# A change to a kernel

A Trainium2 kernel in raw Bass for eight cores. Each change is traced through the code before it is run; then its result is given, and at the end why.

## The inputs

From the reference program:

~~~python
kernel_name = 'mk_seq_postln_d1_jaxref_1024_dd55cb'
def setup_inputs(seed: int = 0):
    np.random.seed(seed)
    _w = jnp.asarray
    def _L0_attn_setup():
        import jax, jax.numpy as jnp
        import numpy as np
        B, S, HID = (2, 2048, 1024)
        NH, NKV, D = (16, 4, 64)
        SCALE = 1.0 / np.sqrt(D).astype(np.float32)
        SOFTCAP = 30.0
        WINDOW = 1024
        NEG = -1e+30
        key = jax.random.key(seed)
        kx, kq, kk, kv, ko = jax.random.split(key, 5)
        std = 0.02
        return {'x': jax.random.normal(kx, (B, S, HID), jnp.float32), 'Wq': jax.random.normal(kq, (NH * D, HID), jnp.float32) * std, 'Wk': jax.random.normal(kk, (NKV * D, HID), jnp.float32) * std, 'Wv': jax.random.normal(kv, (NKV * D, HID), jnp.float32) * std, 'Wo': jax.random.normal(ko, (HID, NH * D), jnp.float32) * std}
    _L0_attn_in = _L0_attn_setup()
    def _L0_ffn_setup():
        import jax, jax.numpy as jnp
        import numpy as np
        EPS = 1e-05
        def _quantize(W):
            gamma = jnp.mean(jnp.abs(W))
            return jnp.clip(jnp.round(W / (gamma + EPS)), -1.0, 1.0)
        key = jax.random.key(seed)
        k_x, k_w1, k_b1, k_w2, k_b2 = jax.random.split(key, 5)
        n_embd = 1024
        d_ff = 4 * n_embd
        B, S = (4, 4096)
        bound1 = 1.0 / np.sqrt(n_embd)
        bound2 = 1.0 / np.sqrt(d_ff)
        x = jax.random.normal(k_x, (B, S, n_embd), dtype=jnp.float32)
        W1 = jax.random.uniform(k_w1, (d_ff, n_embd), jnp.float32, -bound1, bound1)
        b1 = jax.random.uniform(k_b1, (d_ff,), jnp.float32, -bound1, bound1)
        W2 = jax.random.uniform(k_w2, (n_embd, d_ff), jnp.float32, -bound2, bound2)
        b2 = jax.random.uniform(k_b2, (n_embd,), jnp.float32, -bound2, bound2)
        return {'x': x, 'W1': W1, 'b1': b1, 'W2': W2, 'b2': b2}
    _L0_ffn_in = _L0_ffn_setup()
    _d = {
        "L0_attn_x": _L0_attn_in["x"],
        "L0_attn_Wq": _L0_attn_in["Wq"],
        "L0_attn_Wk": _L0_attn_in["Wk"],
        "L0_attn_Wv": _L0_attn_in["Wv"],
        "L0_attn_Wo": _L0_attn_in["Wo"],
        "L0_ffn_W1": _L0_ffn_in["W1"],
        "L0_ffn_b1": _L0_ffn_in["b1"],
        "L0_ffn_W2": _L0_ffn_in["W2"],
        "L0_ffn_b2": _L0_ffn_in["b2"],
    }
    _x0 = _d["L0_attn_x"]
    _d["L0_attn_x"] = jax.random.normal(jax.random.fold_in(jax.random.key(seed), 1), (4, 4096, 1024), dtype=_x0.dtype)
    del _x0
    return _d
~~~

## The kernel

This version passes the check below. Parts that the changes do not touch are left out, as marked.

~~~python
import numpy as np
import ml_dtypes
from contextlib import ExitStack
import concourse.bass as bass
import concourse.mybir as mybir
from concourse.bass_utils import run_bass_kernel_spmd
F32 = mybir.dt.float32
BF16 = mybir.dt.bfloat16
FP8 = mybir.dt.float8e4
AF = mybir.ActivationFunctionType
ALU = mybir.AluOpType
AX = mybir.AxisListType
NEG = -1.0e30
ROUND = 12582912.0
B, S, DM = 4, 4096, 1024
NH, NKV, HD = 16, 4, 64
WINDOW = 1024
QTOK = 2048
CTX = 3072
DCH = DM // 128
NCB = CTX // 512
NBLK = QTOK // 512
NREL = 9
CTXCH = CTX // 128
DFF = 4096
NFC = DFF // 128
EPS = 1e-5
QCNT = float(DM * DFF)
# ... lines 29 to 35 stand in the diff
def spread(slots, first, per, items):
    for n, item in enumerate(items):
        slots[first + int(n / per)].append(item)
def f1_items(k):
    return [("f1", k, fc) for fc in range(NFC)]
def f2_items(k, lo, hi):
    return [("f2", k, dc * 4 + q) for dc in range(lo, hi) for q in range(4)]
def wo_items(k):
    return [("wo", k, hc) for hc in range(DCH)]
def k_item(cb, p):
    return ("k", cb, p)
def v_items(cb):
    return [("v", cb, 0), ("v", cb, 1)]
def q_items(cb, half):
    return [("q", cb, half * 4 + j) for j in range(4)]
def unit(u):
    blk, rest = divmod(u, 8)
    p, j = divmod(rest, 4)
    return blk, p, blk * 4 + j
PROLOGUE = (q_items(2, 0) + [("k", 0, 0), ("s", 0, 0), ("s", 1, 0)] + v_items(0)
# ... lines 56 to 63 stand in the diff
    spread(fill, 3, 1.63,
           [k_item(0, 1), k_item(1, 1), k_item(2, 1)] + q_items(2, 1)
# ... lines 66 to 82 stand in the diff
    late = (f1_items(2)[:6] + [("st2", 1, 0), ("st2", 1, 1)] + f1_items(2)[6:]
            + f2_items(2, 0, 1) + wo_items(3) + f2_items(2, 1, 4)
# ... lines 85 to 122 stand in the diff
    groups, scalar_n, vector_n = {}, 0, 0
    order = [(item, "v") for item in PROLOGUE if item[0] != "s"]
    for c in range(NSLOT):
        for pos, item in enumerate(FILL[c]):
            few = len(FILL[c]) < 3
            order.append((item, "s" if item[0] == "f1" and pos in (0, 2) and not few else "v"))
    n = 0
    for item, who in order:
        if item[0] == "f2" and item[2] % 4:
            groups[item] = groups[(item[0], item[1], item[2] // 4 * 4)]
            continue
        if who == "s":
            scalar_n += 1
            groups[item] = (n, "s", scalar_n)
# ... lines 137 to 141 left out
GROUP = group_table()
BY_INDEX = {v[0]: v for v in GROUP.values()}
def tile_table():
    tiles, last = {}, []
    for c in range(NSLOT):
        for kind, k, j in FILL[c]:
            if kind == "wo":
                key = ("wo", k, j)
            elif kind == "f1":
                key = ("f1", k, j // 2)
            elif kind == "f2":
                key = ("f2", k, j // 2)
            else:
                continue
            if key not in tiles:
                tiles[key] = len(last)
                last.append(0)
# ... lines 159 to 165 stand in the diff
    loads = []
    for i in range(NPASS):
        loads.append((AUX_AT[("gamma", i - 4, 0)] if i >= 4 else -1, "gamma", i, 0))
        loads.append((QUANT_AT[max(i - 3, 0)], "quant", i, 0))
    for (kind, k, t), m in TILES.items():
        key = at[TILE_LAST[m - NRING]] if m >= NRING else free
# ... lines 172 to 185 stand in the diff
def build_nc():
    nc = bass.Bass("TRN2", target_bir_lowering=False)
    xP = nc.dram_tensor("xP", [NCB, 128, DCH * 512], F32, kind="ExternalInput").ap()
    wqP = nc.dram_tensor("wqP", [2, 128, DCH * 512], F32, kind="ExternalInput").ap()
    wkP = nc.dram_tensor("wkP", [128, DCH * 256], F32, kind="ExternalInput").ap()
    wvP = nc.dram_tensor("wvP", [128, DCH * 256], F32, kind="ExternalInput").ap()
    woP = nc.dram_tensor("woP", [DCH, 128, DCH * 128], F32, kind="ExternalInput").ap()
    w1P = nc.dram_tensor("w1P", [32, 128, 1024], F32, kind="ExternalInput").ap()
    w2P = nc.dram_tensor("w2P", [32, 128, 1024], F32, kind="ExternalInput").ap()
    b1c = nc.dram_tensor("b1c", [128, NFC], F32, kind="ExternalInput").ap()
    b2c = nc.dram_tensor("b2c", [128, DCH], F32, kind="ExternalInput").ap()
    trimask = nc.dram_tensor("trimask", [128, 1024], BF16, kind="ExternalInput").ap()
    identin = nc.dram_tensor("identin", [128, 128], BF16, kind="ExternalInput").ap()
    validrep = nc.dram_tensor("validrep", [128, CTXCH * 64], BF16, kind="ExternalInput").ap()
    outP = nc.dram_tensor("outP", [NBLK, 128, DCH * 512], F32, kind="ExternalOutput").ap()
# ... lines 201 to 204 left out
    with es:
        sem = {name: es.enter_context(nc.semaphore(name)) for name in SEMS}
        sb = lambda name, shape, dt: es.enter_context(nc.sbuf_tensor(name, shape, dt))
# ... lines 208 to 218 left out
        lim = sb("lim", [128, 2], F32)
        nlim = sb("nlim", [128, 2], F32)
# ... lines 221 to 224 left out
        QT = sb("QT", [128, NBLK * DCH * 512], BF16)
        QT_r = QT[:].rearrange("p (b c q) -> p b c q", b=NBLK, c=DCH)
# ... lines 227 to 229 left out
        x2a = sb("x2a", [128, DCH * 512], F32)
        mean1 = sb("mean1", [128, 512], F32)
        rstd1 = sb("rstd1", [128, 512], F32)
        mean2 = sb("mean2", [128, 512], F32)
# ... lines 234 to 236 left out
        qld = [sb(f"qld{i}", [128, 1024], F32) for i in range(3)]
        qout = [sb(f"qout{i}", [128, 1024], BF16) for i in range(NQO)]
        with ExitStack() as early:
            sbe = lambda name, shape, dt: early.enter_context(nc.sbuf_tensor(name, shape, dt))
            qin = [sbe(f"qin{i}", [128, 1024], F32) for i in range(4)]
            xb2 = sbe("xb2", [128, DCH * 512], BF16)
            wq_h1 = sbe("wq_h1", [128, DCH * 512], BF16)
            xb1 = sbe("xb1", [128, DCH * 512], BF16)
            xb0 = sbe("xb0", [128, DCH * 512], BF16)
            wq_h0 = sbe("wq_h0", [128, DCH * 512], BF16)
            wk_bf = sbe("wk_bf", [128, DCH * 256], BF16)
            wv_bf = sbe("wv_bf", [128, DCH * 256], BF16)
            xb3 = sbe("xb3", [128, DCH * 512], BF16)
            xb = [xb0, xb1, xb2, xb3]
            wq_h = [wq_h0, wq_h1]
        x2b_t = sb("x2b_t", [128, DCH * 512], F32)
        hT = sb("hT", [128, NFC * 512], BF16)
        ring = [sb(f"ring{i}", [128, 1024], BF16) for i in range(NRING)]
        sq1 = sb("sq1", [128, DCH * 512], BF16)
        sq2 = sb("sq2", [128, DCH * 512], BF16)
        x2 = [x2a, x2b_t]
        ring8 = [r[:].bitcast(FP8) for r in ring]
        spsP = [ps(f"spsP{i}", [128, 1024]) for i in range(2)]
# ... lines 260 to 266 stand in the diff
            return ring8[TILES[tile] % NRING][:, fc_or_dc * 128:(fc_or_dc + 1) * 128]
        def p_sync(sync):
            def load_tile(kind, k, t):
                m = TILES[(kind, k, t)]
                if m >= NRING:
                    sync.wait_ge(sem["g"], TILE_LAST[m - NRING] + 1)
                else:
                    sync.wait_ge(sem["g"], max(g_done(("k", 5, 1)), g_done(("q", 5, 3))))
                if kind == "wo" and k == 0:
                    sync.wait_ge(sem["wos"], 16 * DCH)
                if kind == "wo":
                    dst, src = ring[m % NRING][:, :], wob[t]
                else:
                    item = t if kind == "f1" else 16 + t
                    if k == 0:
                        for n in (2 * item, 2 * item + 1):
                            sync.wait_ge(sem[f"qout{n % NQO}"], 16 * (n // NQO + 1))
                    dst, src = ring8[m % NRING][:, :], (w1q if kind == "f1" else w2q)[t]
                sync.dma_start(dst, src).then_inc(sem[f"w{m % NRING}"], 16)
            def x_load(k):
                if k >= 2:
                    sync.wait_ge(sem[f"ost{k % 2}"], 16 * (k // 2))
                if k == 1:
                    sync.wait_ge(sem["q1red"], NPASS)
                sync.dma_start(x2[k % 2][:, :], xP[k + 2]).then_inc(sem[f"xl{k % 2}"], 16)
            def gamma_load(i):
                if i >= 4:
                    sync.wait_ge(sem["q1red"], i - 3)
                src = w1P[i] if i < 32 else w2P[i - 32]
# ... lines 296 to 306 stand in the diff
            sync.dma_start(b2_sb[:, :], b2c).then_inc(sem["bl"], 16)
            sync.wait_ge(sem["gwk"], 16)
            sync.dma_start(vrep[:, :], validrep).then_inc(sem["vrl"], 16)
            sync.wait_ge(sem["xb2"], 16)
            for _, kind, a, b in sync_order():
                if kind == "gamma":
                    gamma_load(a)
                elif kind == "quant":
                    quant_load(a)
                elif kind == "x":
# ... lines 317 to 329 stand in the diff
                ins.then_inc(sem["gch"], 1)
                ch[0] += 1
                gpsimd.wait_ge(sem["gch"], ch[0])
            def xb_load(cb):
                buf, count = xbuf_of[cb]
                if cb == 4:
                    gpsimd.wait_ge(sem["g"], g_done(("k", 0, 1)))
                    gpsimd.wait_ge(sem["q1red"], 6)
                elif cb == 5:
                    gpsimd.wait_ge(sem["g"], g_done(("k", 1, 1)))
# ... lines 340 to 346 stand in the diff
            xb_load(1)
            gpsimd.dma_start(wq_h[1][:, :], wqP[1]).then_inc(sem["gwq1"], 16)
# ... lines 349 to 363 stand in the diff
                gpsimd.tensor_scalar(qout[i % NQO][:, :], q, -ROUND, 1.0, ALU.add, ALU.mult
                                     ).then_inc(sem["q2cmp"], 1)
                gpsimd.wait_ge(sem["q2cmp"], i + 1)
                dst = (w1q if i < 32 else w2q)[(i % 32) // 2][:, (i % 2) * 1024:(i % 2 + 1) * 1024]
                gpsimd.dma_start(dst, qout[i % NQO][:, :]).then_inc(sem[f"qout{i % NQO}"], 16)
            def ln1_center(k):
                gpsimd.wait_ge(sem["gd"], GROUP[("st1", k, 0)][2])
                xk = x2[k % 2]
                for dc in range(DCH):
# ... lines 373 to 403 stand in the diff
                if n >= 2:
                    _, who, count = BY_INDEX[n - 2]
                    tensor.wait_ge(sem["ga" if who == "s" else "gd"], count)
                return gps[n % 2]
            def evacuated(item):
                _, who, count = GROUP[item]
# ... lines 410 to 416 stand in the diff
                tensor.wait_ge(sem[f"w{m % NRING}"], 16 * (m // NRING + 1))
            def proj_k(cb, p):
                x = have_x(cb)
                tensor.wait_ge(sem["gwk"], 16)
                out = bank(("k", cb, p))
                for dc in range(DCH):
                    mm = tensor.matmul(out[:, :], wk_bf[:, dc * 256 + p * 128: dc * 256 + p * 128 + 128],
                                       x[:, dc * 512:(dc + 1) * 512],
                                       start=(dc == 0), stop=(dc == DCH - 1))
                mm.then_inc(sem["g"], 1)
            def proj_v(cb, h):
                x = have_x(cb)
                tensor.wait_ge(sem["gwv"], 16)
                out = bank(("v", cb, h))
                for t in range(2):
                    tc = 2 * h + t
                    for dc in range(DCH):
                        mm = tensor.matmul(out[:, t * 256:(t + 1) * 256],
                                           x[:, dc * 512 + tc * 128: dc * 512 + tc * 128 + 128],
                                           wv_bf[:, dc * 256:(dc + 1) * 256],
                                           start=(dc == 0), stop=(dc == DCH - 1))
                mm.then_inc(sem["g"], 1)
            def proj_q(cb, ch):
                x = have_x(cb)
# ... lines 441 to 446 stand in the diff
                                       start=(dc == 0), stop=(dc == DCH - 1))
                mm.then_inc(sem["g"], 1)
            def wo(k, hc):
                tile_in(("wo", k, hc))
                if hc == 0:
                    tensor.wait_ge(sem["normd"], 8 * (k + 1))
                w = ring[TILES[("wo", k, hc)] % NRING]
                out = bank(("wo", k, hc))
                for jc in range(DCH):
                    mm = tensor.matmul(out[:, :], w[:, jc * 128:(jc + 1) * 128], QT_r[:, k, jc, :],
                                       start=(jc == 0), stop=(jc == DCH - 1))
                mm.then_inc(sem["g"], 1)
            def gamma_sums(w):
                tensor.wait_ge(sem["gpart"], w + 1)
                out = bank(("gam", w, 0))
# ... lines 462 to 468 stand in the diff
                    tensor.wait_ge(s, DCH * k + dc + 1)
                    rhs = QT_r[:, k, dc, :] if which == 0 else sq[:, dc * 512:(dc + 1) * 512]
                    mm = tensor.matmul(out[:, :], ones_bf[:, :], rhs,
                                       start=(dc == 0), stop=(dc == DCH - 1))
                mm.then_inc(sem["g"], 1)
            def ffn1(k, fc):
                tile = ("f1", k, fc // 2)
                tile_in(tile)
                out = bank(("f1", k, fc))
                for dc in range(DCH):
                    if fc == 0:
                        tensor.wait_ge(sem["x2b"], DCH * k + dc + 1)
                    mm = tensor.matmul(out[:, :], weight(tile, (fc % 2) * 8 + dc), QT_r[:, k, dc, :],
                                       start=(dc == 0), stop=(dc == DCH - 1))
                mm.then_inc(sem["g"], 1)
            def ffn2(k, j):
# ... lines 485 to 487 left out
                if j == 0:
                    evacuated(("f1", k, NFC - 1))
                    evacuated(("f1", k, NFC - 2))
                out = bank(("f2", k, dc * 4)) if q == 0 else gps[GROUP[("f2", k, j)][0] % 2]
# ... lines 492 to 498 left out
            def item(it):
                kind, k, j = it
                if kind == "k":
                    proj_k(k, j)
                elif kind == "v":
                    proj_v(k, j)
                elif kind == "q":
                    proj_q(k, j)
                elif kind == "wo":
                    wo(k, j)
                elif kind == "gam":
                    gamma_sums(k)
                elif kind == "f1":
                    ffn1(k, j)
                elif kind == "f2":
# ... lines 514 to 516 left out
            def scores(T):
# ... lines 518 to 529 left out
                for par in range(2):
                    base = par * 64
                    mm = tensor.matmul(
                        out[:, par * 512:(par + 1) * 512],
                        KT[base:base + 64, p * CTX + ca * 128: p * CTX + ca * 128 + 128],
                        QT_r[base:base + 64, blk, p * 4:(p + 1) * 4, q0:q0 + 128],
# ... lines 536 to 567 left out
                mm.then_inc(sem["pv"], 1)
            tensor.wait_ge(sem["consts"], 1)
            tensor.wait_ge(sem["lds"], 16 * 2)
            early = 0
            for it in PROLOGUE:
                if it[0] == "s":
                    scores(it[1])
                    early += 1
                else:
                    item(it)
            tensor.wait_ge(sem["vrl"], 16)
            for c in range(NSLOT):
                if c + 1 < NCHUNK:
# ... lines 581 to 593 stand in the diff
                _, k, fc = it
                n = GROUP[it][0]
                scalar.wait_ge(sem["bl"], 16 * 2)
# ... lines 597 to 602 stand in the diff
            def tanh(T):
                scalar.wait_ge(sem["score"], T + 1)
                if T % 3 == 0 and T >= 3:
                    scalar.wait_ge(sem["expd"], T // 3)
                scalar.activation(Tst[:, (T % 3) * 1024:(T % 3 + 1) * 1024], spsP[T % 2][:, :],
                                  AF.Tanh, scale=1.0 / 240.0).then_inc(sem["tanh"], 1)
            scalar.wait_ge(sem["consts"], 1)
            for c in range(NSLOT):
                if c < NCHUNK:
                    for T in range(3 * c, 3 * c + 3):
                        tanh(T)
                if c >= 1 and len(FILL[c - 1]) > 2 and GROUP[FILL[c - 1][2]][1] == "s":
                    relu(FILL[c - 1][2])
                if c < NCHUNK:
                    scalar.wait_ge(sem["tanh"], 3 * c + 3)
                    if c >= 2:
                        scalar.wait_ge(sem["pv"], c - 1)
                    scalar.activation(Pst[c % 2][:, :], Tst[:, :], AF.Exp, bias=cm30[:, :],
# ... lines 621 to 626 stand in the diff
            ch = [0]
            def chain(ins):
                ins.then_inc(sem["vch"], 1)
                ch[0] += 1
                vector.wait_ge(sem["vch"], ch[0])
            cq = [0]
            def normalize(u):
                blk, p, qt = unit(u)
                q0 = (qt % 4) * 128
                vector.wait_ge(sem["pv"], 3 * (u + 1))
                vector.reciprocal(den_sb[:, 0:256], pvD[:, 0:256])
                chain(vector.reciprocal(den_sb[:, 256:512], pvD[:, 256:512]))
                vector.tensor_tensor(
                    QT_r[:, qt // 4, p * 4:(p + 1) * 4, q0:q0 + 128],
                    pvO[:].rearrange("p (c q) -> p c q", c=4),
                    den_sb[:].rearrange("p (c q) -> p c q", c=4), ALU.mult
                ).then_inc(sem["normd"], 1)
            def gamma_reduce(i):
                vector.wait_ge(sem[f"qin{i % 4}"], 16 * (i // 4 + 1))
                vector.tensor_reduce(
                    qred[:, (i % 32) * 8:(i % 32) * 8 + 8], qin[i % 4][:].rearrange("p (a x) -> p a x", a=8),
                    AX.X, ALU.add, apply_absolute_value=True).then_inc(sem["q1red"], 1)
            def gamma_parts(w):
                vector.wait_ge(sem["q1red"], 32 * (w + 1))
                vector.tensor_reduce(
                    gpart[:, w * 16:(w + 1) * 16],
                    qred[:, :].rearrange("p (a x) -> p a x", a=16),
                    AX.X, ALU.add).then_inc(sem["gpart"], 1)
            def thresholds(w):
                chain(vector.tensor_scalar(lim[:, w:w + 1], gsum[:, w:w + 1], 1.0 / QCNT, EPS,
                                           ALU.mult, ALU.add))
                vector.tensor_single_scalar(nlim[:, w:w + 1], lim[:, w:w + 1], -1.0, ALU.mult)
                vector.reciprocal(inv[:, w:w + 1], lim[:, w:w + 1]).then_inc(sem["thr"], 1)
            def cast1(k, dc):
                xk = x2[k % 2]
# ... lines 662 to 670 stand in the diff
                vector.wait_ge(sem["gd"], GROUP[("f2", k, dc * 4)][2])
                chain(vector.tensor_copy(QT_r[:, k, dc, :], xk[:, c]))
                vector.tensor_tensor(sq2[:, c], QT_r[:, k, dc, :], QT_r[:, k, dc, :], ALU.mult
# ... lines 674 to 679 stand in the diff
                c = slice(dc * 512, (dc + 1) * 512)
# ... lines 681 to 688 stand in the diff
                if k < 3:
# ... lines 690 to 698 stand in the diff
                kind, k, j = it
                n = GROUP[it][0]
                src = gps[n % 2]
                if kind == "f2" and j % 4 != 3:
                    return
                vector.wait_ge(sem["g"], n + 1)
                if kind == "k":
                    vector.tensor_copy(KT[:, j * CTX + k * 512: j * CTX + k * 512 + 512], src[:, :]
                                       ).then_inc(sem["gd"], 1)
                elif kind == "v":
                    vector.tensor_copy(Vv[:, (k * 4 + 2 * j) * 256: (k * 4 + 2 * j) * 256 + 512],
                                       src[:, :]).then_inc(sem["gd"], 1)
# ... lines 711 to 718 stand in the diff
                    vector.tensor_reduce(
                        gsum[:, k:k + 1], src[:, 0:16], AX.X, ALU.add).then_inc(sem["gd"], 1)
                    vector.wait_ge(sem["gd"], GROUP[it][2])
                elif kind == "f1":
                    vector.wait_ge(sem["bl"], 16 * 2)
                    vector.tensor_scalar(hT[:, j * 512:(j + 1) * 512], src[:, :],
                                         b1_sb[:, j:j + 1], 0.0, ALU.add, ALU.max
                                         ).then_inc(sem["gd"], 1)
# ... lines 727 to 732 stand in the diff
                else:
                    mean = mean1 if kind == "st1" else mean2
                    if j == 0:
                        if kind == "st2" and k >= 1:
                            vector.wait_ge(sem["ln2o"], DCH * k)
                        vector.tensor_single_scalar(mean[:, :], src[:, :], 1.0 / DM, ALU.mult
                                                    ).then_inc(sem["gd"], 1)
                        vector.wait_ge(sem["gd"], GROUP[it][2])
                    else:
                        m = SQRT_OF[(kind, k)]
                        if m >= 1:
                            vector.wait_ge(sem["rs1"], sum(1 for key, o in SQRT_OF.items()
                                                           if o < m and key[0] == "st1"))
                            vector.wait_ge(sem["rs2"], sum(1 for key, o in SQRT_OF.items()
                                                           if o < m and key[0] == "st2"))
                        chain(vector.tensor_tensor(var_sb[:, :], mean[:, :], mean[:, :], ALU.mult))
                        vector.scalar_tensor_tensor(var_sb[:, :], src[:, :], 1.0 / DM, var_sb[:, :],
                                                    ALU.mult, ALU.subtract).then_inc(sem["gd"], 1)
                        vector.wait_ge(sem["gd"], GROUP[it][2])
                        vector.tensor_scalar(var_sb[:, :], var_sb[:, :], 0.0, EPS, ALU.max, ALU.add
                                             ).then_inc(sem["var"], 1)
            def side_work(task):
                kind, k, j = task
                if kind == "gamma":
                    gamma_reduce(k)
                elif kind == "thr":
                    thresholds(k)
                elif kind == "rstd1":
                    rstd_1(k)
                elif kind == "cast1":
# ... lines 763 to 773 stand in the diff
            for c in range(NSLOT):
# ... lines 775 to 780 stand in the diff
                first = 1 if c % 3 == 2 and AUX[c] and AUX[c][0][0] == "gamma" else 0
                for task in AUX[c][:first]:
                    side_work(task)
                if c % 3 == 2 and c < NCHUNK:
                    normalize(c // 3)
                for it in FILL[c][2:]:
# ... lines 787 to 793 stand in the diff
            blk.tensor(p_tensor)
            blk.vector(p_vector)
            blk.scalar(p_scalar)
    return nc
_NC = None
def _get_nc():
    global _NC
    if _NC is None:
        _NC = build_nc()
    return _NC
def _rows(a, lead):
    return a.reshape(lead, 128, -1).transpose(1, 0, 2)
def _host_inputs(inputs):
# ... lines 807 to 833 left out
    m0 = np.where(u <= qi, NEG, 0.0).astype(np.float32)
    m8 = np.where(u > qi, NEG, 0.0).astype(np.float32)
# ... lines 836 to 842 left out
    for c in range(8):
        b, h = c // 2, c % 2
        qstart = h * QTOK
        xc = np.zeros((CTX, DM), dtype=np.float32)
        lo = qstart - WINDOW
        if lo < 0:
            xc[-lo:, :] = x[b, 0:qstart + QTOK, :]
        else:
            xc[:, :] = x[b, lo:qstart + QTOK, :]
        xP = np.ascontiguousarray(
            xc.reshape(NCB, 512, DCH, 128).transpose(0, 3, 2, 1).reshape(NCB, 128, DCH * 512))
# ... lines 854 to 857 left out
        m["xP"] = xP
        m["validrep"] = np.ascontiguousarray(_rows(valid, CTXCH).reshape(128, CTXCH * 64))
        in_maps.append(m)
    return in_maps
def kernel(**inputs):
# ... lines 863 to 866 left out
    for c in range(8):
        b, h = c // 2, c % 2
        o = res.results[c]["outP"].reshape(NBLK, 128, DCH, 512)
        out[b, h * QTOK:(h + 1) * QTOK, :] = o.transpose(0, 3, 2, 1).reshape(QTOK, DM)
    return out
~~~

## The check

Each version is built for the chip and then run in the instruction-level simulator with its race detector on. The run must end, and the outputs must be finite and agree with the reference within bounds. A version can fail by a data race, a semaphore race, a deadlock, NaN or inf, wrong values, a read of memory that it has not written, or a refusal by the build. The simulator fills memory that was never written with NaN and refuses most reads of bytes that still belong to an earlier tile. The race detector takes semaphore waits and drains, with what follows from them, as order. Queue order serves between TensorE's matmuls and transposes, except in the row-tile case below; on another engine it does not order a compute instruction's write after an earlier compute instruction's read, whatever the distance. It also counts as data races, when nothing orders them, two engines on one PSUM bank and 32-partition quadrant, reads included; two matmuls from different row tiles of one tiling mode into one bank and quadrant; and two Pool instructions in which different Q7 cores both read or both write the same 16 partitions, the cores being counted from each operand's start partition. A wait on an engine's compute instruction covers its earlier compute instructions. Most reads of SBUF or PSUM bytes last written under another tensor's name are refused, padding included.

## Change 1, to the kernel above

~~~diff
--- before.py
+++ after.py
@@ -29,7 +29,7 @@
 NUNIT = 32
 NTILE = NUNIT * NREL
 NCHUNK = NTILE // 3
-NSLOT = 129
+NSLOT = 131
 NRING = 6
 NPASS = 64
 NQO = 2
@@ -56,8 +56,9 @@
             + [("s", 2, 0), ("s", 3, 0), ("k", 1, 0), ("s", 4, 0)])
 SQRT_OF = {("st1", 0): 0, ("st1", 1): 1, ("st2", 0): 2, ("st1", 2): 3, ("st2", 1): 4,
            ("st1", 3): 5, ("st2", 2): 6, ("st2", 3): 7}
-COST = {"gamma": 1.25, "cast1": 0.95, "rstd1": 3.4, "norm1": 1.25}
-ROOM = (3.8, 3.8, 1.3)
+COST = {"gamma": 1.25, "cast1": 0.5, "center": 0.8, "rstd1": 3.4, "norm1": 0.8, "scale1": 0.8, "clip": 0.8}
+ROOM = (2.6, 3.8, 1.3)
+EARLY = ("norm1",)
 def plan():
     fill = [[] for _ in range(NSLOT)]
     spread(fill, 0, 2, [k_item(2, 0)] + v_items(1) + v_items(2))
@@ -66,17 +67,17 @@
            + [k_item(3, 0)] + v_items(3) + q_items(3, 0) + [k_item(3, 1)]
            + [k_item(4, 0)] + v_items(4) + q_items(4, 0) + [k_item(4, 1)]
            + [k_item(5, 0)] + v_items(5) + q_items(5, 0) + [k_item(5, 1)] + q_items(3, 1))
-    fill[16].append(("gam", 0, 0))
+    fill[19].append(("gam", 0, 0))
     spread(fill, 25, 2, wo_items(0) + q_items(4, 1)[:2] + [("st1", 0, 0), ("st1", 0, 1)]
            + q_items(4, 1)[2:] + q_items(5, 1))
-    spread(fill, 34, 2, f1_items(0))
-    fill[43].append(("gam", 1, 0))
+    spread(fill, 34, 1.85, f1_items(0))
+    fill[46].append(("gam", 1, 0))
     first = f2_items(0, 0, 1)
     for dc in range(1, 4):
         first += wo_items(1)[3 * dc - 3:3 * dc] + f2_items(0, dc, dc + 1)
     first += f2_items(0, 4, 5) + [("st1", 1, 0), ("st1", 1, 1)] + f2_items(0, 5, 8)
-    spread(fill, 50, 2.2, first)
-    spread(fill, 69, 3.3,
+    spread(fill, 52, 2.3, first)
+    spread(fill, 71, 3.3,
            f1_items(1)[:6] + [("st2", 0, 0), ("st2", 0, 1)] + f1_items(1)[6:]
            + f2_items(1, 0, 1) + wo_items(2) + f2_items(1, 1, 4)
            + [("st1", 2, 0), ("st1", 2, 1)] + f2_items(1, 4, 8))
@@ -85,38 +86,46 @@
             + [("st1", 3, 0), ("st1", 3, 1)] + f2_items(2, 4, 8)
             + f1_items(3)[:6] + [("st2", 2, 0), ("st2", 2, 1)] + f1_items(3)[6:]
             + f2_items(3, 0, 8) + [("st2", 3, 0), ("st2", 3, 1)])
-    spread(fill, 92, 4, late)
+    spread(fill, 94, 4, late)
     where = {item: c for c in range(NSLOT) for item in fill[c]}
     aux = [[] for _ in range(NSLOT)]
     used = [0.0] * NSLOT
-    def pack(first, tasks, share=1.0, over=0.0):
+    def pack(first, tasks, over=0.0):
         c = first
         for task in tasks:
-            while used[c] + COST[task[0]] > share * ROOM[c % 3] + over and c < NSLOT - 1:
+            while used[c] + COST[task[0]] > ROOM[c % 3] + over and c < NSLOT - 1:
                 c += 1
             aux[c].append(task)
             used[c] += COST[task[0]]
-    sqrt_at = {}
+    sqrt_at, square_at = {}, {}
     for k in range(NBLK):
         c = where[("wo", k, DCH - 1)]
-        pack(c, [("cast1", k, dc) for dc in range(DCH)], 1.0, 5.0)
-        c = where[("st1", k, 1)] + 1
-        sqrt_at[c] = SQRT_OF[("st1", k)]
-        pack(c, [("rstd1", k, 0)], 1.0, 3.5)
-        pack(c + 1, [("norm1", k, dc) for dc in range(DCH)], 1.0, 4.0)
+        pack(c, [("cast1", k, dc) for dc in range(DCH)], 4.0)
+        square_at[c + 1] = k
+        c = where[("st1", k, 1)]
+        if k == 0:
+            pack(c, [("center", k, dc) for dc in range(DCH)], 4.0)
+        sqrt_at[c + 1] = SQRT_OF[("st1", k)]
+        pack(c + 1, [("rstd1", k, 0)], 4.0)
+        pack(c + 2, [("norm1", k, dc) for dc in range(DCH)], 2.2)
+        assert all(("norm1", k, dc) not in aux[n] for dc in range(DCH)
+                   for n in range(where[("f1", k, 0)], NSLOT))
+        if k == 0:
+            pack(where[("f1", k, 0)], [("scale1", k, dc) for dc in range(DCH)])
         c = where[("st2", k, 1)] + (1 if k < 3 else 0)
         sqrt_at[c] = SQRT_OF[("st2", k)]
         aux[c + (1 if k < 3 else 0)].append(("rstd2", k, 0))
     pack(2, [("gamma", i, 0) for i in range(32)])
-    aux[16].append(("thr", 0, 0))
-    for n, i in enumerate(range(32, 46)):
-        pack(18 + n, [("gamma", i, 0)])
-    pack(33, [("gamma", i, 0) for i in range(46, NPASS)])
-    assert max(c for c in range(NSLOT) if ("gamma", 31, 0) in aux[c]) < 16
-    assert max(c for c in range(NSLOT) if ("gamma", 63, 0) in aux[c]) < 43
-    aux[43].append(("thr", 1, 0))
-    return fill, aux, sqrt_at
-FILL, AUX, SQRT_AT = plan()
+    aux[19].append(("thr", 0, 0))
+    for n, i in enumerate(range(32, NPASS)):
+        pack(20 + n * 4 // 5, [("gamma", i, 0)], 1.3)
+    assert all(("gamma", 31, 0) not in aux[c] for c in range(19, NSLOT))
+    assert all(("gamma", 63, 0) not in aux[c] for c in range(46, NSLOT))
+    aux[46].append(("thr", 1, 0))
+    for n, i in enumerate(range(32, NPASS)):
+        pack(47 + n * 3 // 5, [("clip", i, 0)])
+    return fill, aux, sqrt_at, square_at
+FILL, AUX, SQRT_AT, SQUARE_AT = plan()
 WHERE = {item: c for c in range(NSLOT) for item in FILL[c]}
 AUX_AT = {task: c for c in range(NSLOT) for task in AUX[c]}
 def group_table():
@@ -159,7 +168,7 @@
             last[tiles[key]] = GROUP[(kind, k, j)][0]
     return tiles, last
 TILES, TILE_LAST = tile_table()
-QUANT_AT = ([15 + n * 2 // 3 for n in range(32)] + [43 + n * 2 // 3 for n in range(32)])
+QUANT_AT = ([20 + n * 5 // 6 for n in range(32)] + [47 + n * 3 // 5 for n in range(32)])
 def sync_order():
     at = {GROUP[item][0]: c for item, c in WHERE.items()}
     free = max(WHERE[("k", 5, 1)], WHERE[("q", 5, 3)]) + 1
@@ -172,14 +181,13 @@
         if k == 0 and kind != "wo":
             key = max(key, QUANT_AT[(0 if kind == "f1" else 32) + 2 * t + 1] + 1)
         loads.append((key, kind, k, t))
-    loads.append((8, "x", 0, 0))
     loads.append((AUX_AT[("gamma", NPASS - 1, 0)] + 1, "x", 1, 0))
     loads.append((WHERE[("wo", 2, 0)] - 2, "x", 2, 0))
     loads.append((WHERE[("wo", 3, 0)] - 2, "x", 3, 0))
     return sorted(loads, key=lambda load: load[0])
-SEMS = ("consts", "lds", "vrl", "bl", "gwk", "gwv", "gwq0", "gwq1", "xb0", "xb1", "xb2", "xb3", "wos",
+SEMS = ("consts", "xf0", "xf1", "xcast", "lds", "vrl", "bl", "gwk", "gwv", "gwq0", "gwq1", "xb0", "xb1", "xb2", "xb3", "wos",
         "qin0", "qin1", "qin2", "qin3", "q1red", "gpart", "thr", "vch",
-        "qld0", "qld1", "qld2", "q2cmp", "qout0", "qout1", "xc",
+        "qld0", "qld1", "qld2", "q2cmp", "qout0", "qout1", "xc", "xn", "xc2", "sq1", "qclip",
         "score", "tanh", "expd", "pv", "normd", "g", "ga", "gd",
         "w0", "w1", "w2", "w3", "w4", "w5", "xl0", "xl1",
         "cast1", "cast2", "var", "sqd", "rs1", "rs2", "x2b", "gch", "ln2o", "ln2v", "ost0", "ost1", "ost3")
@@ -260,7 +268,7 @@
         pvO = ps("pvO", [128, 512])
         pvD = ps("pvD", [128, 512])
         gps = [ps(f"gps{i}", [128, 512]) for i in range(2)]
-        xbuf_of = {2: (0, 16), 0: (1, 16), 1: (2, 16), 3: (3, 16), 4: (1, 32), 5: (2, 32)}
+        xbuf_of = {2: (0, 0), 0: (1, 16), 1: (2, 16), 3: (3, 16), 4: (1, 32), 5: (2, 32)}
         def g_done(item):
             return GROUP[item][0] + 1
         def weight(tile, fc_or_dc):
@@ -296,11 +304,14 @@
                 sync.dma_start(qin[i % 4][:, :], src).then_inc(sem[f"qin{i % 4}"], 16)
             def quant_load(i):
                 if i == 0:
-                    sync.wait_ge(sem["q1red"], 28)
+                    sync.wait_ge(sem["q1red"], 30)
                 if i >= 3:
                     sync.wait_ge(sem["q2cmp"], i - 2)
                 src = w1P[i] if i < 32 else w2P[i - 32]
                 sync.dma_start(qld[i % 3][:, :], src).then_inc(sem[f"qld{i % 3}"], 16)
+            for h in range(2):
+                c = slice(h * 2048, (h + 1) * 2048)
+                sync.dma_start(x2a[:, c], xP[2][:, c]).then_inc(sem[f"xf{h}"], 16)
             sync.dma_start(id_sb[:, :], identin).then_inc(sem["lds"], 16)
             sync.dma_start(tri_sb[:, :], trimask).then_inc(sem["lds"], 16)
             sync.dma_start(b1_sb[:, :], b1c).then_inc(sem["bl"], 16)
@@ -317,13 +328,13 @@
                     x_load(a)
                 else:
                     load_tile(kind, a, b)
-            for dc in range(4, DCH):
-                sync.wait_ge(sem["ln2v"], dc - 3)
+            for dc in range(DCH):
+                sync.wait_ge(sem["ln2v"], dc + 1)
                 sync.dma_start(outP[3][:, dc * 512:(dc + 1) * 512],
                                x2[1][:, dc * 512:(dc + 1) * 512]).then_inc(sem["ost3"], 16)
             sync.wait_ge(sem["ost0"], 16 * 2)
-            sync.wait_ge(sem["ost1"], 16 + 16 * 4)
-            sync.wait_ge(sem["ost3"], 16 * 4)
+            sync.wait_ge(sem["ost1"], 16)
+            sync.wait_ge(sem["ost3"], 16 * DCH)
         def p_gpsimd(gpsimd):
             ch = [0]
             def chain(ins):
@@ -340,7 +351,6 @@
                     gpsimd.wait_ge(sem["q1red"], 14)
                 gpsimd.dma_start(xb[buf][:, :], xP[cb]).then_inc(sem[f"xb{buf}"], 16)
             gpsimd.dma_start(wq_h[0][:, :], wqP[0]).then_inc(sem["gwq0"], 16)
-            xb_load(2)
             gpsimd.dma_start(wk_bf[:, :], wkP).then_inc(sem["gwk"], 16)
             xb_load(0)
             gpsimd.dma_start(wv_bf[:, :], wvP).then_inc(sem["gwv"], 16)
@@ -349,15 +359,19 @@
             for cb in (3, 4, 5):
                 xb_load(cb)
             for hc in range(DCH):
-                gpsimd.wait_ge(sem["q1red"], 20 + hc)
+                gpsimd.wait_ge(sem["q1red"], 25 + hc)
                 gpsimd.dma_start(wob[hc], woP[hc]).then_inc(sem["wos"], 16)
             def quantize(i):
                 w = i // 32
                 if i % 32 == 0:
                     gpsimd.wait_ge(sem["thr"], w + 1)
-                gpsimd.wait_ge(sem[f"qld{i % 3}"], 16 * (i // 3 + 1))
                 q = qld[i % 3][:, :]
-                chain(gpsimd.tensor_scalar(q, q, lim[:, w:w + 1], nlim[:, w:w + 1], ALU.min, ALU.max))
+                if i < 32:
+                    gpsimd.wait_ge(sem[f"qld{i % 3}"], 16 * (i // 3 + 1))
+                    chain(gpsimd.tensor_scalar(q, q, lim[:, w:w + 1], nlim[:, w:w + 1],
+                                               ALU.min, ALU.max))
+                else:
+                    gpsimd.wait_ge(sem["qclip"], i - 31)
                 chain(gpsimd.tensor_scalar(q, q, inv[:, w:w + 1], ROUND, ALU.mult, ALU.add))
                 if i >= NQO:
                     gpsimd.wait_ge(sem[f"qout{i % NQO}"], 16 * (i // NQO))
@@ -373,31 +387,42 @@
                     c = slice(dc * 512, (dc + 1) * 512)
                     gpsimd.tensor_tensor(xk[:, c], xk[:, c], mean1[:, :], ALU.subtract
                                          ).then_inc(sem["xc"], 1)
+            def ln1_scale(k):
+                xk = x2[k % 2]
+                for dc in range(DCH):
+                    c = slice(dc * 512, (dc + 1) * 512)
+                    gpsimd.wait_ge(sem["x2b"], DCH * k + dc + 1)
+                    gpsimd.tensor_tensor(xk[:, c], xk[:, c], rstd1[:, :], ALU.mult
+                                         ).then_inc(sem["xn"], 1)
             def ln2_out(k):
                 gpsimd.wait_ge(sem["rs2"], k + 1)
                 xk = x2[k % 2]
-                for dc in range(DCH if k < 3 else 4):
+                for dc in range(DCH):
                     c = slice(dc * 512, (dc + 1) * 512)
                     chain(gpsimd.tensor_tensor(xk[:, c], xk[:, c], mean2[:, :], ALU.subtract))
                     gpsimd.tensor_tensor(xk[:, c], xk[:, c], rstd2[:, :], ALU.mult
                                          ).then_inc(sem["ln2o"], 1)
-                    if k == 3:
-                        gpsimd.wait_ge(sem["ln2o"], k * DCH + dc + 1)
-                        gpsimd.dma_start(outP[k][:, c], xk[:, c]).then_inc(sem["ost1"], 16)
-                if k < 3:
-                    gpsimd.wait_ge(sem["ln2o"], (k + 1) * DCH)
-                    gpsimd.dma_start(outP[k], xk[:, :]).then_inc(sem[f"ost{k % 2}"], 16)
+                gpsimd.wait_ge(sem["ln2o"], (k + 1) * DCH)
+                gpsimd.dma_start(outP[k], xk[:, :]).then_inc(sem[f"ost{k % 2}"], 16)
+            def ln2_center(k):
+                gpsimd.wait_ge(sem["gd"], GROUP[("st2", k, 0)][2])
+                xk = x2[k % 2]
+                for dc in range(DCH):
+                    c = slice(dc * 512, (dc + 1) * 512)
+                    gpsimd.tensor_tensor(xk[:, c], xk[:, c], mean2[:, :], ALU.subtract
+                                         ).then_inc(sem["xc2"], 1)
             for i in range(NPASS):
                 quantize(i)
-                if i == 23:
-                    ln1_center(0)
             ln1_center(1)
+            ln1_scale(1)
             ln2_out(0)
             ln1_center(2)
+            ln1_scale(2)
             ln2_out(1)
             ln1_center(3)
+            ln1_scale(3)
             ln2_out(2)
-            ln2_out(3)
+            ln2_center(3)
         def p_tensor(tensor):
             def bank(item):
                 n = GROUP[item][0]
@@ -410,7 +435,8 @@
                 tensor.wait_ge(sem["ga" if who == "s" else "gd"], count)
             def have_x(cb):
                 buf, count = xbuf_of[cb]
-                tensor.wait_ge(sem[f"xb{buf}"], count)
+                if cb != 2:
+                    tensor.wait_ge(sem[f"xb{buf}"], count)
                 return xb[buf]
             def tile_in(tile):
                 m = TILES[tile]
@@ -441,6 +467,8 @@
                 tensor.wait_ge(sem[f"gwq{ch // 4}"], 16)
                 out = bank(("q", cb, ch))
                 for dc in range(DCH):
+                    if cb == 2 and ch == 0:
+                        tensor.wait_ge(sem["xcast"], dc + 1)
                     c0 = dc * 512 + (ch % 4) * 128
                     mm = tensor.matmul(out[:, :], wq_h[ch // 4][:, c0:c0 + 128],
                                        x[:, dc * 512:(dc + 1) * 512],
@@ -462,7 +490,10 @@
                 tensor.matmul(out[:, 0:16], ones_f32[:, :], gpart[:, w * 16:(w + 1) * 16],
                               start=True, stop=True).then_inc(sem["g"], 1)
             def stats(kind, k, which):
-                s = sem["cast1" if kind == "st1" else "cast2"]
+                if kind == "st1":
+                    s = sem["cast1" if which == 0 else "sq1"]
+                else:
+                    s = sem["cast2"]
                 sq = sq1 if kind == "st1" else sq2
                 out = bank((kind, k, which))
                 for dc in range(DCH):
@@ -581,13 +612,14 @@
                     for T in (3 * c + 3, 3 * c + 4):
                         if T >= early:
                             scores(T)
-                for it in FILL[c][:2]:
+                cut = 4 if c in SQRT_AT else 2
+                for it in FILL[c][:cut]:
                     item(it)
                 if c + 1 < NCHUNK:
                     scores(3 * c + 5)
                 if c < NCHUNK:
                     pv(c)
-                for it in FILL[c][2:]:
+                for it in FILL[c][cut:]:
                     item(it)
         def p_scalar(scalar):
             def relu(it):
@@ -597,6 +629,11 @@
                 scalar.wait_ge(sem["g"], n + 1)
                 scalar.activation(hT[:, fc * 512:(fc + 1) * 512], gps[n % 2][:, :], AF.Relu,
                                   bias=b1_sb[:, fc:fc + 1], scale=1.0).then_inc(sem["ga"], 1)
+            def squares(k):
+                for dc in range(DCH):
+                    scalar.wait_ge(sem["cast1"], DCH * k + dc + 1)
+                    scalar.activation(sq1[:, dc * 512:(dc + 1) * 512], QT_r[:, k, dc, :], AF.Square
+                                      ).then_inc(sem["sq1"], 1)
             def sigma(n):
                 scalar.wait_ge(sem["var"], n + 1)
                 scalar.activation(sig_sb[:, :], var_sb[:, :], AF.Sqrt).then_inc(sem["sqd"], 1)
@@ -621,6 +658,8 @@
                                       scale=30.0).then_inc(sem["expd"], 1)
                 if FILL[c] and GROUP[FILL[c][0]][1] == "s":
                     relu(FILL[c][0])
+                if c in SQUARE_AT:
+                    squares(SQUARE_AT[c])
                 if c in SQRT_AT:
                     sigma(SQRT_AT[c])
         def p_vector(vector):
@@ -662,9 +701,19 @@
                 c = slice(dc * 512, (dc + 1) * 512)
                 if dc == 0:
                     vector.wait_ge(sem["gd"], GROUP[("wo", k, DCH - 1)][2])
-                chain(vector.tensor_copy(QT_r[:, k, dc, :], xk[:, c]))
-                vector.tensor_tensor(sq1[:, c], QT_r[:, k, dc, :], QT_r[:, k, dc, :], ALU.mult
-                                     ).then_inc(sem["cast1"], 1)
+                vector.tensor_copy(QT_r[:, k, dc, :], xk[:, c]).then_inc(sem["cast1"], 1)
+            def clip(i):
+                vector.wait_ge(sem[f"qld{i % 3}"], 16 * (i // 3 + 1))
+                vector.tensor_scalar(qld[i % 3][:, :], qld[i % 3][:, :], lim[:, 1:2], nlim[:, 1:2],
+                                     ALU.min, ALU.max).then_inc(sem["qclip"], 1)
+            def center(k, dc):
+                c = slice(dc * 512, (dc + 1) * 512)
+                vector.tensor_tensor(x2[k % 2][:, c], x2[k % 2][:, c], mean1[:, :], ALU.subtract
+                                     ).then_inc(sem["xc"], 1)
+            def scale1(k, dc):
+                c = slice(dc * 512, (dc + 1) * 512)
+                vector.tensor_tensor(x2[k % 2][:, c], x2[k % 2][:, c], rstd1[:, :], ALU.mult
+                                     ).then_inc(sem["xn"], 1)
             def cast2(k, dc):
                 xk = x2[k % 2]
                 c = slice(dc * 512, (dc + 1) * 512)
@@ -674,6 +723,8 @@
                                      ).then_inc(sem["cast2"], 1)
             def rstd_1(k):
                 vector.wait_ge(sem["sqd"], SQRT_OF[("st1", k)] + 1)
+                if k >= 1:
+                    vector.wait_ge(sem["xn"], DCH * k)
                 vector.reciprocal(rstd1[:, :], sig_sb[:, :]).then_inc(sem["rs1"], 1)
             def norm1(k, dc):
                 xk = x2[k % 2]
@@ -681,8 +732,8 @@
                 if dc == 0:
                     vector.wait_ge(sem["rs1"], k + 1)
                 vector.wait_ge(sem["xc"], DCH * k + dc + 1)
-                chain(vector.tensor_tensor(xk[:, c], xk[:, c], rstd1[:, :], ALU.mult))
-                vector.tensor_copy(QT_r[:, k, dc, :], xk[:, c]).then_inc(sem["x2b"], 1)
+                vector.tensor_tensor(QT_r[:, k, dc, :], xk[:, c], rstd1[:, :], ALU.mult
+                                     ).then_inc(sem["x2b"], 1)
             def rstd_2(k):
                 vector.wait_ge(sem["sqd"], SQRT_OF[("st2", k)] + 1)
                 vector.reciprocal(rstd2[:, :], sig_sb[:, :]).then_inc(sem["rs2"], 1)
@@ -690,9 +741,9 @@
                     return
                 vector.wait_ge(sem["rs2"], k + 1)
                 xk = x2[k % 2]
-                for dc in range(4, DCH):
+                for dc in range(DCH):
                     c = slice(dc * 512, (dc + 1) * 512)
-                    chain(vector.tensor_tensor(xk[:, c], xk[:, c], mean2[:, :], ALU.subtract))
+                    vector.wait_ge(sem["xc2"], dc + 1)
                     vector.tensor_tensor(xk[:, c], xk[:, c], rstd2[:, :], ALU.mult
                                          ).then_inc(sem["ln2v"], 1)
             def evacuate(it):
@@ -711,8 +762,8 @@
                 elif kind == "q":
                     vector.tensor_copy(QT_r[:, k - 2, j, :], src[:, :]).then_inc(sem["gd"], 1)
                 elif kind == "wo":
-                    if j == 0:
-                        vector.wait_ge(sem[f"xl{k % 2}"], 16 * (k // 2 + 1))
+                    if j == 0 and k >= 1:
+                        vector.wait_ge(sem[f"xl{k % 2}"], 16 * ((k + 1) // 2))
                     xs = x2[k % 2][:, j * 512:(j + 1) * 512]
                     vector.tensor_tensor(xs, src[:, :], xs, ALU.add).then_inc(sem["gd"], 1)
                 elif kind == "gam":
@@ -727,6 +778,7 @@
                 elif kind == "f2":
                     dc = j // 4
                     xs = x2[k % 2][:, dc * 512:(dc + 1) * 512]
+                    vector.wait_ge(sem["xn"], DCH * k + dc + 1)
                     vector.scalar_tensor_tensor(xs, src[:, :], b2_sb[:, dc:dc + 1], xs,
                                                 ALU.add, ALU.add).then_inc(sem["gd"], 1)
                     cast2(k, dc)
@@ -763,11 +815,21 @@
                     cast1(k, j)
                 elif kind == "norm1":
                     norm1(k, j)
+                elif kind == "center":
+                    center(k, j)
+                elif kind == "scale1":
+                    scale1(k, j)
+                elif kind == "clip":
+                    clip(k)
                 else:
                     rstd_2(k)
             vector.memset(ones_bf[:, :], 1.0)
             vector.memset(ones_f32[:, :], 1.0)
             vector.memset(cm30[:, :], -30.0).then_inc(sem["consts"], 1)
+            for dc in range(DCH):
+                vector.wait_ge(sem[f"xf{dc // 4}"], 16)
+                vector.tensor_copy(xb[0][:, dc * 512:(dc + 1) * 512],
+                                   x2a[:, dc * 512:(dc + 1) * 512]).then_inc(sem["xcast"], 1)
             for it in PROLOGUE:
                 if it[0] != "s":
                     evacuate(it)
@@ -775,6 +837,9 @@
                 for w in range(2):
                     if ("gam", w, 0) in FILL[c]:
                         gamma_parts(w)
+                for task in AUX[c]:
+                    if task[0] in EARLY:
+                        side_work(task)
                 for it in FILL[c][:2]:
                     if GROUP[it][1] == "v":
                         evacuate(it)
@@ -787,7 +852,8 @@
                     if GROUP[it][1] == "v":
                         evacuate(it)
                 for task in AUX[c][first:]:
-                    side_work(task)
+                    if task[0] not in EARLY:
+                        side_work(task)
         with nc.Block() as blk:
             blk.sync(p_sync)
             blk.gpsimd(p_gpsimd)
~~~

### Trace

1. Hunks in order.
- Constants: NSLOT 131, COST/ROOM retuned, `EARLY = ("norm1",)`.
- `plan()`: fills moved, new side tasks `center`, `scale1`, `clip`, new `square_at`; QUANT_AT moved.
- SEMS: adds xf0, xf1, xcast, xn, xc2, sq1, qclip. The x load for block 0 goes.
- sync: `x2a` loaded in two halves at the start; the last output is stored by sync alone.
- gpsimd: cb 2 load removed; clip for i >= 32 moves to Vector; `ln1_scale` and `ln2_center` added; `ln1_center(0)` removed.
- tensor: xcast wait, sq1 wait, `cut` of 4 in sqrt slots.
- scalar: `squares(k)` writes sq1.
- vector: clip, center, scale1, one-step norm1, xn waits, start cast from x2a, EARLY loop.

2. Start cast. Two DMAs raise xf0 and xf1 to 16 each; Vector waits `sem[f"xf{dc // 4}"]`, writes xb[0], and raises xcast to 8. The prologue opens with q_items(2, 0), and `proj_q(2, 0)` waits xcast 1..8. Later cb 2 readers follow on TensorE. `wo` k=0 later rewrites x2a, after g counts that follow those waits. This closes. x loads: k=1 raises xl1 to 16, k=2 raises xl0 to 16, k=3 raises xl1 to 32; `16 * ((k + 1) // 2)` gives 16, 16, 32. Matches.

3. squares. Scalar waits `cast1` at 8k+dc+1, reads QT_r and writes sq1, an SBUF write legal for ScalarE. sq1 lies over wv_bf and part of xb3. The first cast1 waits the evacuation of wo(0, 7), which TensorE issues after the v projections and the cb 3 projections, so their reads are ordered. In later blocks cast1 follows the earlier st1 sums through g. norm1 overwrites QT_r after rs1, which follows sqd, var and the st1 sums. Closed.

4. nlim read by `clip` on Vector. `thresholds(1)` in slot 46 writes nlim without chaining it, and the Trainium skill's Vector page warns that the DRAIN does not make a same-engine read-after-write safe. Is there a wait before clip(32) in slot 47? 47 % 3 = 2, so `normalize(15)` runs before the later aux tasks; its `chain(vector.reciprocal(...))` waits vch for an instruction after the nlim write. That covers it.

5. Block 0 packing. wo(0, 7) is in slot 28, st1(0, 1) in slot 30. cast1: 8 x 0.5 = 4.0 in slot 28. center: 8 x 0.8 = 6.4 under 2.6 + 4.0 in slot 30. rstd1: 3.4 in slot 31. norm1: slot 32 allows 1.3 + 2.2 = 3.5, so four; slot 33 takes four. f1(0, 0) is in slot 34, so the assert holds, and every norm1 follows its center and rstd1 though it runs early in its slot. scale1 fills slots 34 to 36, before f2(0, 0) in slot 52. xn reaches 8 in time. Between norm1's read and scale1's write, the f1(0, 0) evacuation waits g, and that matmul waited x2b 8. Closed.

6. Gamma asserts. First half: slot 2 takes one, each triple of slots six, so 31 remain for slots 3 to 18; gamma 31 falls in 18, below 19. Second half: bases 20 to 44 with 1.3 over; the crowding at slots 28 to 36 is absorbed by slots 37 to 41, and the last fall near 44, below 46. The build asserts hold.

7. Block 1 slots. `spread(fill, 52, 2.3, first)`. Items of `first`: 4 f2, then 3 wo + 4 f2, 3 wo + 4 f2, 2 wo + 4 f2, giving 24; 4 f2 give 28; st1(1, 0) and st1(1, 1) are items 28 and 29. 28/2.3 = 12.17 and 29/2.3 = 12.6, so both are in slot 64. wo(1, 7) is item 19, 19/2.3 = 8.26, slot 60.
- cast1: slot 60, 4.0 under 2.6 + 4.0.
- rstd1(1): `pack(c + 1, ...)` at slot 65; 65 % 3 = 2, limit 1.3 + 4.0 = 5.3; it fits, used[65] = 3.4.
- norm1(1): from slot 66; 66 % 3 = 0, limit about 4.8, so five or six there (at least 4.0 used) and the rest in 67.
f1(1, 0) is in slot 71, so the assert on norm1 passes.

8. Clip slots. `pack(47 + n * 3 // 5, [("clip", i, 0)])` with no overrun, after all the above has been charged. First: n=0, slot 47, limit 1.3, fits. Middle: n=16 (clip 48), 48 // 5 = 9, slot 56. Near the end: n=29 (clip 61), 87 // 5 = 17, slot 64, limit 3.8, fits. n=30 and n=31 (clips 62, 63): 90 // 5 = 93 // 5 = 18, base slot 65. There 3.4 + 0.8 exceeds 1.3. Slot 66 has at least 4.0 used, beyond 2.6. Slot 67 (67 % 3 = 1, limit 3.8) has room after its two or three norm1. So clip(62) and clip(63) land in slot 67 or later.

9. Does anything in Vector's slot 66 need those clips? Slot 66 begins with the EARLY loop, hence norm1(1, 0): `vector.wait_ge(sem["xc"], DCH * k + dc + 1)` = 9. xc gets 8 from Vector's center(0), which is packed for k == 0 only. The ninth comes from Pool's `ln1_center(1)`. Pool runs `for i in range(NPASS): quantize(i)` first, and the old `i == 23` insertion is gone. quantize(62) waits `sem["qclip"], i - 31` = 31. The only qclip increment is `clip`; clips 32 to 61 give 30. The 31st is clip(62), on Vector in slot 67, behind the blocked norm1 in slot 66.

10. Is there an escape? Vector's program is a fixed sequence of waits, so clip(62) cannot pass norm1(1, 0). Pool cannot reach `ln1_center(1)` without qclip 32. xc has no other writer in the code. Before the change Pool clipped by itself and had no wait on a Vector side task at this point. The cycle is: Vector waits xc 9; Pool waits qclip 31; clip(62) sits behind Vector's wait. It does not depend on timing.

11. Remaining places. f2 tiles in slots 52 to 64 need clips 32 to about 53, whose bases precede them, so no earlier cycle appears. xn is shared by Vector (8) and Pool (from x2b of block 1), and x2b follows the scale1 increments on Vector. `rstd_1(1)` waits xn 8, already met. The tail, with ln2_center(3) raising xc2 to 8 and sync waiting ln2v 1..8 and ost3 128, agrees in count but is never reached.

12. Weighing: no race found before slot 66 among the printed lines, and the build asserts hold. The certain fault is the Vector and Pool cycle in slot 66, met on every schedule. The forecast is a deadlock.

Verdict before the run: it deadlocks (chance of passing: 4 in 100).

### Result

The version deadlocked.

~~~text
DeadlockException: Deadlock detected!
simulate(): machine quiescent with 5 timeline(s) still parked — deadlock:
  Core 0: DVE waits for PL, PL waits for DVE.
  Core 0: DVE is stuck at I-8247 (EventSemaphore, just before kernel.py:735): xc (Sem130) is 8 and must be >= 9. PL I-1266 (TensorTensor, kernel.py:388) would add 1, but comes 15 instructions after I-1251, where PL is stuck; 23 more instructions would add to it.
  Core 0: PL is stuck at I-1251 (EventSemaphore, just before kernel.py:375): qclip (Sem134) is 30 and must be >= 31. DVE I-8271 (TensorScalarPtr, kernel.py:707) would add 1, but comes 24 instructions after I-8247, where DVE is stuck; 1 more instruction would add to it.
  Core 0: PE is stuck at I-4626 (EventSemaphore, just before kernel.py:525): gd (Sem142) is 114 and must be >= 115. DVE I-8261 (TensorScalarPtr, kernel.py:782) would add 1, but comes 14 instructions after I-8247, where DVE is stuck; 99 more instructions would add to it.
  Core 0: SP is stuck at I-472 (EventSemaphore, just before kernel.py:293): qout0 (Sem128) is 496 and must be >= 512. PL I-1257 (DMACopy, kernel.py:382) would add 16, but comes 6 instructions after I-1251, where PL is stuck.
  Core 0: ACT is stuck at I-9561 (EventSemaphore, just before kernel.py:644): score (Sem135) is 209 and must be >= 210. PE I-4637 (Matmult, kernel.py:563) would add 1, but comes 11 instructions after I-4626, where PE is stuck; 78 more instructions would add to it.
~~~

## Trying a fix

Step 9 of the trace found this, with the slots from step 8. DVE waits at 735 for xc 9 in `norm1(1, 0)`; PL waits for qclip 31 while it has 30. The missing increment, I-8271 at line 707, is `clip(62)`, 24 instructions behind DVE's wait.

~~~diff
--- before.py
+++ after.py
@@ -124,5 +124,7 @@
     aux[46].append(("thr", 1, 0))
     for n, i in enumerate(range(32, NPASS)):
-        pack(47 + n * 3 // 5, [("clip", i, 0)])
+        pack(47 + n * 3 // 5, [("clip", i, 0)], 4.0)
+    assert all(("clip", i, 0) not in aux[c] for i in range(32, NPASS)
+               for c in range(where[("st1", 1, 1)] + 2, NSLOT))
     return fill, aux, sqrt_at, square_at
 FILL, AUX, SQRT_AT, SQUARE_AT = plan()
~~~

Slot 65 now allows 1.3 + 4.0 = 5.3, and 3.4 + 0.8 + 0.8 = 5.0 fits, so both last clips precede slot 66. Slot 60 holds 4.0 + 1.6 = 5.6 under 6.6. Loads 62 and 63 have key 63, ahead of their clips, so Pool can finish quantizing. The assert keeps this order. The risk is a fault after slot 66 that the deadlock hid; the later counts agree. Chance of passing: 83 in 100.

The patched version passed the check.

The pass confirms the forecast, the tail after slot 66 included, though the patched version was not run on a chip. The patch cures the fault: both last clips now sit in slot 65, and the assert, which the run did not test alone, guards that order. It lets clips go 4.0 over the `ROOM` limit, so slots such as 60 and 65 hold more Vector work. Another place is Pool's program, with `ln1_center(1)` issued before the last `quantize` calls.

## Why change 1 failed

The rule comes from the code and the message: each engine's stream is sequential, so clip(62) cannot pass the blocked wait of norm1(1, 0), and Pool cannot bring `ln1_center(1)` forward over `quantize`. Before the change Pool clipped by itself, so once `thresholds(1)` had run its passes waited for no further Vector side task on the way to `ln1_center(1)`. A chip would hang too.

The trace in hindsight. The forecast was right, and for the real cause: steps 8 to 10 decided it.

Step 8 is false where it says "n=16 (clip 48), 48 // 5 = 9, slot 56": n = 15 already took 0.8 of 1.3 there, so it lands in 57. Step 6 is false in "absorbed by slots 37 to 41": the displaced gamma passes land in 29, 31 and 34 to 39, none in 40 or 41. Step 11's "clips 32 to about 53" should end at 51, since f2 items up to dc 4 need tiles 0 to 9. None of these touches the finding.

The first result settles that no earlier failure stops the run. The tail, which step 11 found to agree in count, was reached only in the patched version, and it passed there. No deciding step rested on left-out lines.

To carry over. When part of an in-order engine's work moves to a second engine as scheduled side tasks, work out where every such task lands, capacity overflow included, and check that none for which the first engine waits falls behind a wait of the second engine that only instructions after the first engine's wait can meet.
